# A change to a kernel

A Trainium2 kernel in raw Bass. Each change is traced through the code before it is run; then its result is given, and at the end why.

## The inputs

From the reference program:

~~~python
kernel_name = 'mk_vit_tower_d1_tok_img256_r4_2e78d6'
~~~

The reference program's inputs, by name, type and shape:

~~~text
x: float32 [4, 64, 64, 64]
L0_tok_qkv_w: float32 [192, 64]
L0_tok_qkv_b: float32 [192]
L0_tok_proj_w: float32 [64, 64]
L0_tok_proj_b: float32 [64]
L0_attn_norm_w: float32 [64]
L0_attn_in_proj_w: float32 [256, 64]
L0_attn_conv_w: float32 [128, 1, 4]
L0_attn_conv_b: float32 [128]
L0_attn_A_log: float32 [128, 16]
L0_attn_projB_w: float32 [16, 128]
L0_attn_projC_w: float32 [16, 128]
L0_attn_projDelta_w: float32 [128, 128]
L0_attn_projDelta_b: float32 [128]
L0_attn_D: float32 [128]
L0_attn_out_proj_w: float32 [64, 128]
L0_ffn_router_w1: float32 [64, 32]
L0_ffn_router_b1: float32 [32]
L0_ffn_router_w2: float32 [32, 6]
L0_ffn_router_b2: float32 [6]
L0_ffn_expert_w1: float32 [6, 64, 64]
L0_ffn_expert_b1: float32 [6, 64]
L0_ffn_expert_w2: float32 [6, 64, 64]
L0_ffn_expert_b2: float32 [6, 64]
L0_ffn_expert_w3: float32 [6, 64, 64]
L0_ffn_expert_b3: float32 [6, 64]
~~~

## The kernel

This version passes the check below. Parts that the changes do not touch are left out, as marked.

~~~python
from contextlib import ExitStack
import numpy as np
import concourse.bass as bass
from concourse import mybir
F32 = mybir.dt.float32
F32R = mybir.dt.float32r
BF16 = mybir.dt.bfloat16
ALU = mybir.AluOpType
ACT = mybir.ActivationFunctionType
X_AXIS = mybir.AxisListType.X
B, IMG, C = 4, 64, 64
HEADS, HD, WIN = 8, 8, 8
L = IMG * IMG
CH = 1024
NCH = B * L // CH
PER_IMAGE = L // CH
BAND = 512
NW = IMG // WIN
DI, NS, TAPS = 128, 16, 4
GD = 128 // NS
NU = DI // GD
E, EP, RH = 6, 3, 32
LN_EPS = 1e-5
RMS_EPS = 1.1920929e-07
SCALE = HD ** -0.5
ROOT = C ** -0.5
KEPT = [("ident", 128), ("wq", 128), ("wq2", 128), ("wk", 128), ("wk2", 128), ("wv", 128), ("bias_qk", 4),
# ... lines 28 to 32 left out
ONCE = [("bv_rep", 128), ("wp_row", 64), ("normw", 1), ("conv_in", 128), ("conv_tap", 256), ("z_in", 128),
        ("d_skip", 1), ("a_log", NU), ("rb1", 1), ("rw2", E)]
APART = [("eb3", NW * C)]
PACKED = KEPT + ONCE + APART
SELECT = [("unit_sel", 8 * 128), ("w_sel", EP * 128)]
def columns(plan):
    at, out = 0, {}
    for name, n in plan:
        out[name] = (at, at + n)
        at += n
    return out, at
COL, N_PACKED = columns(PACKED)
SEL, N_SELECT = columns(SELECT)
N_KEPT = sum(n for _, n in KEPT)
N_ONCE = sum(n for _, n in ONCE)
A_USES = [("xT", 0), ("k", 1), ("q", 0), ("k2", 1), ("q2", 0), ("v0", 0), ("v1", 1), ("S0", 0), ("S1", 0)]
for _w in range(NW):
    A_USES += [(f"P{_w}", 0)] + ([(f"S{_w + 2}", 0)] if _w + 2 < NW else [])
A_USES += [(f"T{_w}", 1) for _w in range(NW)] + [("oT", 0), ("proj", 1)]
B_USES = [(n, int(n == "z1")) for n in ("n0", "n1", "conv0", "conv1", "z0", "z1", "d0", "d1", "c0", "c1")]
PAIRED = (0, 3, 1, 4, 2, 5)
W_USES = [(f"wb_{_j}", 0) for _j in PAIRED]
G_USES = [(f"{_n}_{_e}", 0) for _e in range(EP) for _n in ("h1", "h2")]
F_USES = [(n, 0) for n in ("mo", "fT", "r", "lg", "h1_0", "h2_0", "h1_1", "h2_1", "h1_2", "h2_2", "wT", "outT", "out")]
LAYERS = ("h1_0", "h2_0", "h1_1", "h2_1", "h1_2", "h2_2")
LAYERS_PE = {15 + _i: _n for _i, _n in enumerate(LAYERS)}
LAYERS_ACT = {16 + _i: _n for _i, _n in enumerate(LAYERS)}
SLOTS = 2 * NU
AT = {"S": [9 + 2 * _w for _w in range(NW)], "max": [11 + 2 * _w for _w in range(NW)],
      "T": [12 + 2 * _w for _w in range(NW)], "P": [13 + 2 * _w for _w in range(NW)]}
class Signal:
    def __init__(self, sem, per):
        self.sem, self.per = sem, per
    def at(self, chunk, k):
        return max(chunk * self.per + k, 0)
class Use:
    def __init__(self, bank, filled, drained, index):
        self.bank, self.index = bank, index
        self.fills, self.drains = filled, drained
        self.filled, self.drained = filled.sem, drained.sem
    def opens(self, chunk):
        return self.drains.at(chunk, self.index)
    def full(self, chunk):
        return self.fills.at(chunk, self.index + 1)
    def empty(self, chunk):
        return self.drains.at(chunk, self.index + 1)
def tower(nc, x, packed, select, out):
    with ExitStack() as ctx:
        def sb(name, shape, dt=F32):
            return ctx.enter_context(nc.sbuf_tensor(name, shape, dt))
        def sem(name):
            return ctx.enter_context(nc.semaphore(name))
        def sig(name, per):
            return Signal(sem(name), per)
        psum = [ctx.enter_context(nc.psum_tensor(f"bank{i}", [128, 512], F32)) for i in range(8)]
        decay_ps, b_ps, y_ps = psum[0:2], psum[2], psum[3]
        def bank_uses(stage, uses, first):
            count = [sum(b == bank for _, b in uses) for bank in range(max(b for _, b in uses) + 1)]
            signals = [(Signal(sem(f"{stage}_filled{b}"), n), Signal(sem(f"{stage}_drained{b}"), n))
                       for b, n in enumerate(count)]
            return {name: Use(psum[first + b], *signals[b], [n for n, x in uses if x == b].index(name))
                    for name, b in uses}
        A = bank_uses("a", A_USES, 4)
        Bk = bank_uses("b", B_USES, 6)
        W = bank_uses("w", W_USES, 6)
        G = bank_uses("g", G_USES, 6)
        F = bank_uses("f", F_USES, 7)
        delta_dram = nc.dram_tensor("delta_rows", (NCH * DI, CH), F32).ap()
        xdel_dram = nc.dram_tensor("xdel_rows", (NCH * DI, CH), F32).ap()
# ... lines 102 to 107 left out
        d_col = sb("d_col", [128, 1])
        a_neg = sb("a_neg", [128, NU])
        h_bias = sb("h_bias", [128, C])
        rw2_2 = sb("rw2_2", [2 * RH, 2 * E])
# ... lines 112 to 123 left out
        att = sb("att", [128, NW, C])
        attT = xT
        hid = sb("hid", [128, NW, C])
        cen = sb("cen", [128, NW, C])
        sq = sb("sq", [128, NW, C])
        lnx = cen
        xn = sq
        h_ln = sb("h_ln", [128, 2, NW, C])
        st_a = sb("st_a", [128, 20, NW])
        xnT = sb("xnT", [128, 3 + CH])
        xz = sb("xz", [128, 2, 4, BAND])
        delta, ex_d, ln_d, xdel = (sb(n, [128, CH]) for n in ("delta", "ex_d", "ln_d", "xdel"))
        c_rep = sb("c_rep", [128, CH])
        dl = sb("dl", [128, 4, BAND])
        xd = sb("xd", [128, 8, BAND])
        hs = sb("hs", [128, 4, BAND])
        hc = sb("hc", [128, 8, BAND])
        state = sb("state", [128, NU])
        y_gated = sb("y_gated", [128, NW, 2, 64])
        h1 = sb("h1", [128, NW, C])
        fcen = sb("fcen", [128, NW, C])
        fsq = sb("fsq", [128, NW, C])
        fn = fsq
        st_f = sb("st_f", [128, 20, NW])
        rt = sb("rt", [128, 14, NW, E])
        w_parts = sb("w_parts", [128, NW, 2, E], F32R)
        fT = sb("fT", [128, 512])
        rh = sb("rh", [2 * RH, 512])
        wT = sb("wT", [4 * E, 512], F32R)
        eb3_2 = sb("eb3_2", [4 * E, 2, C])
        ew3_x = sb("ew3_x", [128, EP * C])
# ... lines 155 to 161 left out
        def col(name, a=0, b=None):
            lo, hi = COL[name]
            lo2, hi2 = lo + a, hi if b is None else lo + b
            if lo >= N_KEPT:
                return once[:, lo2 - N_KEPT:hi2 - N_KEPT]
            return wts[:, lo2:hi2]
        def rows(name, n, a=0, b=None):
            return col(name, a, b)[0:n]
        loaded, staged, placed, opened = sem("loaded"), sem("staged"), sem("placed"), sem("opened")
        setup_pe, setup_act, setup_dve, setup_pool = sem("setup_pe"), sem("setup_act"), sem("setup_dve"), sem("setup_pool")
# ... lines 172 to 176 left out
        rec_ready = sig("rec_ready", 1)
        att_ready = sig("att_ready", 1)
        ln1_dve = sig("ln1_dve", 2)
        ln1_act = sig("ln1_act", 7)
        ln1_pool = sig("ln1_pool", 15)
        tail_kept = sig("tail_kept", 1)
        silu_ready = sig("silu_ready", 1)
        soft_act = sig("soft_act", 2)
        soft_dve = sig("soft_dve", 1)
        soft_pool = sig("soft_pool", 8)
        kept = sig("kept", 32)
        dl_in = [sig(f"dl_in{i}", SLOTS // 4 * 16) for i in range(4)]
        xd_in = [sig(f"xd_in{i}", SLOTS // 8 * 16) for i in range(8)]
        b_full = sig("b_full", 2)
        decayed = sig("decayed", SLOTS)
        injected = sig("injected", SLOTS)
        scanned = sig("scanned", SLOTS)
        weighted = sig("weighted", SLOTS)
        stated = sig("stated", SLOTS // 2)
        y_quads = sig("y_quads", 8)
        gated = sig("gated", 2)
        skipped = sig("skipped", 2)
        ln2_dve = sig("ln2_dve", 2)
        ln2_act = sig("ln2_act", 4)
        ln2_pool = sig("ln2_pool", 7)
        route_dve = sig("route_dve", 12)
        route_pool = sig("route_pool", 13)
        route_act = sig("route_act", 2)
        stored = sig("stored", 16 * 16)
        def past(k):
            return k >= 0
        def group(n):
            u = n % NU
            return 4 * (u % 4) + u // 4
        def has(k):
            return 0 <= k < NCH
        def ahead(c, n, k):
            at = (c, n + k) if n + k < SLOTS else (c + 1, n + k - SLOTS)
            return at if has(at[0]) else None
        def attention_at(c, n):
            return (c + 3, n - 8) if n >= 8 else (c + 2, n + 24)
        def run(eng, body):
            for c in range(-3, NCH + 2):
                body(c, c % 2)
        block = ctx.enter_context(nc.Block())
        @block.sync
        def _(sp):
            def load(k):
                if past(k - 1):
                    sp.wait_ge(A["xT"].filled, A["xT"].full(k - 1))
                src = x[bass.ts(k, 2 * WIN), :, :].rearrange("(t i) j h -> (i j) t h", i=2)
                for half in range(2):
                    sp.dma_start(xin[:, half::2, :], src[:, 4 * half:4 * half + 4, :]).then_inc(x_in.sem, 16)
            def rows_of(dram, k, g, h):
                at = dram[bass.ds(k * DI + GD * g, GD), BAND * h:BAND * h + BAND]
                return at.unsqueeze(0).to_broadcast([NS, GD, BAND])
            def spread_delta(k, n):
                if n >= 4 or past(k - 1):
                    sp.wait_ge(decayed.sem, decayed.at(k, n - 3))
                sp.dma_start(dl[:, n % 4, :], rows_of(delta_dram, k, group(n), n // NU)).then_inc(dl_in[n % 4].sem, 16)
            def spread_xdel(k, n):
                if n == 0:
                    sp.wait_ge(kept.sem, kept.at(k, 32))
                elif n >= 8 or past(k - 1):
                    sp.wait_ge(scanned.sem, scanned.at(k, n - 7))
                sp.dma_start(xd[:, n % 8, :], rows_of(xdel_dram, k, group(n), n // NU)).then_inc(xd_in[n % 8].sem, 16)
            def heads(k, first, last):
                if first == 0:
                    sp.wait_ge(roped.sem, roped.at(k, 1))
                for i in range(first, last):
                    half, h = i % 2, HEADS // 2 + i // 2
                    p = slice(64 * half + HD * h, 64 * half + HD * h + HD)
                    sp.dma_start(k_heads[p, :, h, :], rot[p, 1, :].rearrange("p (w j) -> p w j", w=NW))\
                      .then_inc(heads_in.sem, 16)
            def queries(k):
                sp.wait_ge(roped.sem, roped.at(k, 2))
                for half in range(2):
                    p, other = slice(64 * half, 64 * half + 64), slice(64 - 64 * half, 128 - 64 * half)
                    sp.dma_start(q_diag[p, :, 64 * half:64 * half + 64],
                                 rot[other, 0, :].rearrange("p (w i) -> p w i", w=NW)).then_inc(heads_in.sem, 16)
            def keep(k, which):
                dram, src, done = ((delta_dram, delta, 6), (xdel_dram, xdel, 8))[which]
                sp.wait_ge(soft_pool.sem, soft_pool.at(k, done))
                sp.dma_start(dram[bass.ts(k, DI), :], src[:, :]).then_inc(kept.sem, 16)
            def store(k, first, last):
                if first == 0:
                    sp.wait_ge(F["out"].drained, F["out"].empty(k))
                for i in range(first, last):
                    par, r = i // WIN, i % WIN
                    dst = out[bass.ts(k * 2 + par, WIN), :, :].rearrange("i (w j) h -> i j w h", w=NW)
                    sp.dma_start(dst[r], res[8 * i:8 * i + 8, :, :]).then_inc(stored.sem, 16)
# ... lines 268 to 318 left out
                sp.dma_start(eb2_x[p, :], packed[other, lo:hi], allow_slow_non_contiguous=True).then_inc(placed, 16)
                lo, hi = COL["rw2"]
            run(sp, body)
            sp.wait_ge(stored.sem, stored.at(NCH - 1, 256))
        @block.tensor
        def _(pe):
            ident = col("ident")
            def turn(to, src, unit, waits):
                if waits:
                    return pe.matmul(to, src, unit, start=True, stop=True)
                return pe.transpose(to, src, unit)
            def spread_b(k, q, h):
                if h == 0:
                    pe.wait_ge(silu_ready.sem, silu_ready.at(k, 1))
                if h or past(k - 1):
                    pe.wait_ge(injected.sem, injected.at(k, NU * h))
                pe.matmul(b_ps[:, :], col("wb"), xz[:, q, h, :], start=True, stop=True).then_inc(b_full.sem, 1)
            def collect(k, q, quad):
                h, i = quad // 4, quad % 4
                if i == 0:
                    pe.wait_ge(skipped.sem, skipped.at(k, h + 1))
                for g in range(4):
                    n = 4 * quad + g
                    pe.wait_ge(weighted.sem, weighted.at(k, n + 1))
                    last = pe.matmul(y_ps[32 * g:32 * g + 32, :], col("y_sel", 32 * i, 32 * i + 32), hc[:, n % 8, :],
                                     start=False, stop=True, skip_group_check=True)
                last.then_inc(y_quads.sem, 1)
            def fill(use, k):
                if use.index or past(k - 1):
                    pe.wait_ge(use.drained, use.opens(k))
            def keys_queries(k, names, weights):
                uses = [A[name] for name in names]
                for use in uses:
                    fill(use, k)
                if names[0] == "k":
                    pe.wait_ge(A["xT"].drained, A["xT"].empty(k))
                for crossed, use in enumerate(uses):
                    for half in range(2):
                        p, to = slice(64 * half, 64 * half + 64), 64 * (half ^ crossed)
                        last = pe.matmul(use.bank[to:to + 64, :], col(weights[crossed], 64 * half, 64 * half + 64)[p], xT[p, :],
                                         start=True, stop=True)
                    last.then_inc(use.filled, 1)
            def attend_first(k, s):
                if s == 1:
                    keys_queries(k, ("k", "q"), ("wk", "wq"))
                if s == 3:
                    keys_queries(k, ("k2", "q2"), ("wk2", "wq2"))
                if s in AT["T"]:
                    turned(k, AT["T"].index(s))
                if s in AT["P"]:
                    values(k, AT["P"].index(s))
            def attend(k, s):
                if s == 0:
                    use = A["xT"]
                    fill(use, k)
                    pe.wait_ge(x_in.sem, x_in.at(k, 32))
                    for i in range(4):
                        last = turn(use.bank[:, 128 * i:128 * i + 128], xin[:, 2 * i:2 * i + 2, :], ident, i == 0)
                    last.then_inc(use.filled, 1)
                for v in range(2):
                    if s == 5 + v:
                        use = A[f"v{v}"]
                        fill(use, k)
                        for i in range(4):
                            w = 4 * v + i
                            for half in range(2):
                                last = pe.matmul(use.bank[64 * half:64 * half + 64, 64 * i:64 * i + 64],
                                                 xT[:, 64 * w:64 * w + 64], col("wv", 64 * half, 64 * half + 64),
                                                 start=True, stop=True)
                        last.then_inc(use.filled, 1)
                if s in AT["S"]:
                    scores(k, AT["S"].index(s))
                if s == 30:
                    use = A["oT"]
                    fill(use, k)
                    pe.wait_ge(att_ready.sem, att_ready.at(k, 1))
                    for i in range(4):
                        last = pe.transpose(use.bank[:, 128 * i:128 * i + 128], att[:, 2 * i:2 * i + 2, :], ident)
                    last.then_inc(use.filled, 1)
                if s == 31:
                    use = A["proj"]
                    fill(use, k)
                    pe.wait_ge(A["oT"].drained, A["oT"].empty(k))
                    for i in range(4):
                        last = pe.matmul(use.bank[:, 128 * i:128 * i + 128], attT[:, 128 * i:128 * i + 128], col("wp"),
                                         start=True, stop=True)
                    last.then_inc(use.filled, 1)
            def scores(k, w):
                use = A[f"S{w}"]
                fill(use, k)
                if w == 0:
                    pe.wait_ge(heads_in.sem, heads_in.at(k, 160))
                    pe.wait_ge(heads_act.sem, heads_act.at(k, HEADS // 2))
                pe.matmul(use.bank[:, :], q_diag[:, w, :], k_heads[:, w, :, :], start=True, stop=True)\
                  .then_inc(use.filled, 1)
            def turned(k, w):
                use = A[f"T{w}"]
                fill(use, k)
                pe.wait_ge(shift_ready.sem, shift_ready.at(k, w + 1))
                for hp in range(4):
                    at = slice(128 * hp, 128 * hp + 128)
                    pe.matmul(use.bank[:, at], k_heads[:, w, 2 * hp:2 * hp + 2, :], q_diag[:, w, :], start=True, stop=True)
                    last = pe.matmul(use.bank[:, at], shift[:, w % 2, 2 * hp:2 * hp + 2, :], ident_b[:, :],
                                     start=False, stop=True, skip_group_check=True)
                last.then_inc(use.filled, 1)
# ... lines 424 to 469 left out
            def from_x(k, q, name, wt, h):
                use = Bk[name]
                fill(use, k)
                pe.matmul(use.bank[:, :], col(wt), xz[:, q, h, :], start=True, stop=True).then_inc(use.filled, 1)
            def second(k, q, n):
                if n == 0:
                    if past(k - 2):
                        pe.wait_ge(W["wb_5"].drained, W["wb_5"].empty(k - 2))
                    from_x(k, q, "c1", "wc", 1)
            def experts(k, n):
                if n == 4:
                    use = F["mo"]
                    fill(use, k)
                    pe.wait_ge(gated.sem, gated.at(k, 2))
                    for w in range(NW):
                        last = pe.matmul(use.bank[:, C * w:C * w + C], y_gated[:, w, :, :], col("w_out"),
                                         start=True, stop=True)
                    last.then_inc(use.filled, 1)
                if n == 12:
                    use = F["fT"]
                    fill(use, k)
                    if has(k + 2):
                        pe.wait_ge(Bk["z1"].drained, Bk["z1"].empty(k + 2))
                    pe.wait_ge(ln2_pool.sem, ln2_pool.at(k, 7))
                    for i in range(4):
                        last = pe.transpose(use.bank[:, 128 * i:128 * i + 128], fn[:, 2 * i:2 * i + 2, :], ident)
                    last.then_inc(use.filled, 1)
                if n == 13:
                    use = F["r"]
                    fill(use, k)
                    pe.matmul(use.bank[0:2 * RH, :], col("rw1"), fT[:, :], start=True, stop=True).then_inc(use.filled, 1)
                if n == 14:
                    use = F["lg"]
                    fill(use, k)
                    for i in range(4):
                        last = pe.matmul(use.bank[:, 2 * E * i:2 * E * i + 2 * E], rh[:, 128 * i:128 * i + 128],
                                         rw2_2[:, :], start=True, stop=True)
                    last.then_inc(use.filled, 1)
                if n == 23:
                    use = F["wT"]
                    fill(use, k)
                    pe.wait_ge(route_pool.sem, route_pool.at(k, 13))
                    for i in range(4):
                        last = pe.transpose(use.bank[0:4 * E, 128 * i:128 * i + 128],
                                            w_parts[:, 2 * i:2 * i + 2, :, :].bitcast(F32), ident)
                    last.then_inc(use.filled, 1)
                if n == 26:
                    use = F["outT"]
                    fill(use, k)
                    for s in range(2):
                        pe.matmul(use.bank[64 * s:64 * s + 64, :], eb3_2[:, s, :], wT[:, :].bitcast(F32),
                                  start=True, stop=True)
                for e, slot in enumerate((27, 29, 31)):
                    if n == slot:
                        layer3(k, e)
                if n == SLOTS + 2:
                    use = F["out"]
                    fill(use, k)
                    for i in range(4):
                        last = pe.transpose(use.bank[:, 128 * i:128 * i + 128], outT[:, 128 * i:128 * i + 128], ident)
                    last.then_inc(use.filled, 1)
            def weights(k, n, before, chunk):
                if 24 <= n < 24 + 2 * EP:
                    j = PAIRED[n - 24]
                    use = W[f"wb_{j}"]
                    fill(use, k)
                    if n == 24:
                        pe.wait_ge(before.drained, before.empty(chunk))
                        pe.wait_ge(F["wT"].drained, F["wT"].empty(k))
                    pe.matmul(use.bank[:, :], w_sel[:, j, :], wT[:, :], start=True, stop=True)\
                      .then_inc(use.filled, 1)
            def layers(k, n, before):
                name = LAYERS_PE.get(n)
                if name:
                    what, e = name.split("_")
                    if what == "h1":
                        layer1(k, int(e), before)
                    else:
                        layer2(k, int(e))
            def layer1(k, e, before):
                uses = F[f"h1_{e}"], G[f"h1_{e}"]
                for use in uses:
                    fill(use, k)
                if e == 0 and before:
                    pe.wait_ge(before[0].drained, before[0].empty(before[1]))
                for s, use in enumerate(uses):
                    p, at = slice(64 * s, 64 * s + 64), 128 * (EP * s + e)
                    pe.matmul(use.bank[:, :], col("ew1", at, at + 128)[p], fT[p, :], start=True, stop=True)\
                      .then_inc(use.filled, 1)
            def layer2(k, e):
                uses = F[f"h2_{e}"], G[f"h2_{e}"]
                for use in uses:
                    fill(use, k)
                for s, use in enumerate(uses):
                    for par in range(2):
                        p, to, at = slice(64 * par, 64 * par + 64), 64 * (par ^ s), 128 * e + 64 * par
                        last = pe.matmul(use.bank[to:to + 64, :], col("ew2", at, at + 64)[p], e1[p, s, :],
                                         start=True, stop=True)
                    last.then_inc(use.filled, 1)
            def layer3(k, e):
                use = F["outT"]
                pe.wait_ge(W[f"wb_{e + EP}"].drained, W[f"wb_{e + EP}"].empty(k))
                for s in range(2):
                    w3 = ew3_x[:, C * e:C * e + C] if s else col("ew3", C * e, C * e + C)
                    last = pe.matmul(use.bank[64 * s:64 * s + 64, :], w3, ew[:, EP * s + e, :],
                                     start=False, stop=True, skip_group_check=True)
                if e == EP - 1:
                    last.then_inc(use.filled, 1)
# ... lines 578 to 606 left out
            pe.wait_ge(loaded, 32)
            pe.matmul(y_ps[:, :], ident, wts[:, 0:BAND], start=True, stop=True).then_inc(opened, 1)
            pe.matmul(b_ps[:, 0:C], rows("bv_rep", 65), rows("wp_row", 65), start=True, stop=True)\
              .then_inc(setup_pe, 1)
# ... lines 611 to 616 left out
        def _(act):
            def tables(name):
                act.preload_act_table_set(name)
            def copy(out_, in_):
                return act.activation(out_, in_, ACT.Copy)
            def decay(k, n):
                g = group(n)
                act.wait_ge(dl_in[n % 4].sem, dl_in[n % 4].at(k, 16 * (n // 4) + 16))
                if n > 1 or past(k - 1):
                    act.wait_ge(scanned.sem, scanned.at(k, n - 1))
                act.activation(decay_ps[n % 2][:, :], dl[:, n % 4, :], ACT.Exp, scale=a_neg[:, g:g + 1])\
                   .then_inc(decayed.sem, 1)
            def values_out(k, s):
# ... lines 630 to 634 left out
                if s in AT["P"]:
# ... lines 636 to 638 left out
                    if w == 0 and past(k - 1):
                        act.wait_ge(att_ready.sem, att_ready.at(k - 1, 1))
                    copy(pv[:, w, :, :], use.bank[:, 0:72].rearrange("p (h c) -> p h c", h=HEADS)).then_inc(use.drained, 1)
            def attend(k, s):
                if s == 0:
                    use = A["xT"]
                    act.wait_ge(use.filled, use.full(k))
                    copy(xT[:, :].rearrange("p (w i j) -> p w i j", w=NW, i=WIN),
                         use.bank[:, :].rearrange("p (i w j) -> p w i j", w=NW, i=WIN)).then_inc(use.drained, 1)
                for v in range(2):
                    if s == 5 + v:
                        use = A[f"v{v}"]
                        act.wait_ge(use.filled, use.full(k))
                        for half in range(2):
                            p = slice(64 * half, 64 * half + 64)
                            last = copy(v_diag[p, 4 * v:4 * v + 4, :, 9 * half:9 * half + 8],
                                        use.bank[p, 0:256].rearrange("p (w g c) -> p w g c", w=4, g=8))
                        last.then_inc(use.drained, 1)
                if s == 30:
                    use = A["oT"]
                    act.wait_ge(use.filled, use.full(k))
                    copy(attT[:, :], use.bank[:, :]).then_inc(use.drained, 1)
            def inv_root(k, st, v, which, half, to, mine, first):
                act.activation(st[:, to, :], st[:, v, :], ACT.Ln, bias=eps[:, which:which + 1]).then_inc(mine.sem, 1)
                act.activation(st[:, half, :], st[:, v, :], ACT.Identity, bias=eps[:, which + 2:which + 3], scale=-0.5)\
                   .then_inc(mine.sem, 1)
                act.wait_ge(mine.sem, mine.at(k, first))
                act.activation(st[:, to + 1, :], st[:, to, :], ACT.Exp, scale=-0.5).then_inc(mine.sem, 1)
            def normalize(k, n):
                if n == 11:
                    act.wait_ge(ln1_pool.sem, ln1_pool.at(k, 2))
                    act.activation(sq[:, :, :], cen[:, :, :], ACT.Square, scale=ROOT).then_inc(ln1_act.sem, 1)
                if n == 15:
                    act.wait_ge(ln1_dve.sem, ln1_dve.at(k, 2))
                    inv_root(k, st_a, 2, 0, 3, 4, ln1_act, 2)
                if n == 24:
                    act.wait_ge(ln1_pool.sem, ln1_pool.at(k, 8))
                    inv_root(k, st_a, 14, 1, 11, 12, ln1_act, 5)
            def prepare(k, q, n):
# ... lines 678 to 696 left out
                for h in range(2):
# ... lines 698 to 704 left out
                    if n == 6 + h:
                        use = Bk[f"z{h}"]
                        act.wait_ge(use.filled, use.full(k))
                        copy(xz[:, q, 2 + h, :], use.bank[:, :]).then_inc(use.drained, 1)
                if n == 8:
                    tables("silu_and_others")
# ... lines 711 to 713 left out
                for h in range(2):
                    if n == 10 + h:
                        use = Bk[f"d{h}"]
                        at = slice(BAND * h, BAND * h + BAND)
                        act.wait_ge(use.filled, use.full(k))
                        if h == 0 and past(k - 1):
                            act.wait_ge(soft_pool.sem, soft_pool.at(k - 1, 8))
                            act.wait_ge(kept.sem, kept.at(k - 1, 32))
                        act.activation(delta[:, at], use.bank[:, :], ACT.Relu, bias=col("delta_b"))
                        act.activation(ex_d[:, at], use.bank[:, :], ACT.Abs, bias=col("delta_b")).then_inc(use.drained, 1)
                if n == 12:
                    act.wait_ge(Bk["d1"].drained, Bk["d1"].empty(k))
                    act.activation(ex_d[:, :], ex_d[:, :], ACT.Exp, scale=-1.0).then_inc(soft_act.sem, 1)
                    act.wait_ge(soft_act.sem, soft_act.at(k, 1))
                    act.activation(ln_d[:, :], ex_d[:, :], ACT.Ln, bias=1.0).then_inc(soft_act.sem, 1)
                if n == 22:
                    rep(k, "c0", 0)
            def second(k, q, n):
                if n == 1:
                    rep(k, "c1", 1)
                if n in (4, 20):
                    skip(k, q, n // 20)
            def skip(k, q, h):
                if h or past(k - 1):
                    act.wait_ge(gated.sem, gated.at(k, h))
                else:
                    act.wait_ge(opened, 1)
                act.activation(y_ps[:, :], xz[:, q, h, :], ACT.Identity, scale=d_col[:, :]).then_inc(skipped.sem, 1)
            def rep(k, name, h):
                use = Bk[name]
                act.wait_ge(use.filled, use.full(k))
                if past(k - 1):
                    act.wait_ge(weighted.sem, weighted.at(k - 1, NU * h + NU))
                copy(c_rep[:, BAND * h:BAND * h + BAND], use.bank[:, :]).then_inc(use.drained, 1)
            def experts(k, n):
                if n == 7:
                    act.wait_ge(ln2_pool.sem, ln2_pool.at(k, 2))
                    act.activation(fsq[:, :, :], fcen[:, :, :], ACT.Square, scale=ROOT).then_inc(ln2_act.sem, 1)
                if n == 9:
                    act.wait_ge(ln2_dve.sem, ln2_dve.at(k, 2))
                    inv_root(k, st_f, 2, 0, 3, 4, ln2_act, 2)
                if n == 12:
                    use = F["fT"]
                    act.wait_ge(use.filled, use.full(k))
                    copy(fT[:, :], use.bank[:, :]).then_inc(use.drained, 1)
                if n == 13:
                    use = F["r"]
                    act.wait_ge(use.filled, use.full(k))
                    act.activation(rh[:, :], use.bank[0:2 * RH, :], ACT.Relu, bias=rb1_2[:, :]).then_inc(use.drained, 1)
                if n == 16:
                    act.wait_ge(route_pool.sem, route_pool.at(k, 1))
                    act.activation(rt[:, 2, :, :], rt[:, 1, :, :], ACT.Exp).then_inc(route_act.sem, 1)
                if n == 21:
                    act.wait_ge(route_pool.sem, route_pool.at(k, 6))
                    act.activation(st_f[:, 14, :], st_f[:, 13, :], ACT.Exp).then_inc(route_act.sem, 1)
                if n == 23:
                    use = F["wT"]
                    act.wait_ge(use.filled, use.full(k))
                    copy(wT[:, :], use.bank[0:4 * E, :]).then_inc(use.drained, 1)
                if n == SLOTS + 1:
                    use = F["outT"]
                    act.wait_ge(use.filled, use.full(k))
                    copy(outT[:, :], use.bank[:, :]).then_inc(use.drained, 1)
            def layers(k, n):
                name = LAYERS_ACT.get(n)
# ... lines 779 to 789 left out
            def heads(k, s):
                if s in (5, 6):
                    for h in (2 * s - 10, 2 * s - 9):
                        if h == 0:
                            act.wait_ge(roped.sem, roped.at(k, 1))
                        act.activation(k_heads[:, :, h, :], rot[:, 1, :].rearrange("p (w j) -> p w j", w=NW), ACT.Copy,
                                       scale=col("headmask", h, h + 1)).then_inc(heads_act.sem, 1)
            def shift_out(k, s):
                if s in AT["max"]:
                    w = AT["max"].index(s)
                    act.wait_ge(A[f"S{w}"].drained, A[f"S{w}"].empty(k))
                    copy(shift[:, w % 2, :, :], neg_max[:, w % 2, :].unsqueeze(2).to_broadcast([128, HEADS, 64]))\
                        .then_inc(shift_ready.sem, 1)
            def body(c, odd):
                for n in range(SLOTS):
# ... lines 805 to 817 left out
                    if has(c - 2):
                        experts(c - 2, SLOTS + n)
                    if has(k):
                        attend(k, s)
# ... lines 822 to 824 left out
                    if has(c + 2):
                        normalize(c + 2, n)
            act.wait_ge(loaded, 32)
            act.activation(a_neg[:, :], col("a_log"), ACT.Exp).then_inc(setup_act, 1)
            act.wait_ge(setup_act, 1)
            act.activation(a_neg[:, :], a_neg[:, :], ACT.Copy, scale=-1.0).then_inc(setup_act, 1)
            act.wait_ge(setup_act, 2)
            tables("natural_log_exp_and_others")
            act.wait_ge(placed, 192)
            act.wait_ge(setup_pool, 15)
            act.wait_ge(setup_dve, 11)
            run(act, body)
        @block.vector
        def _(dve):
            def feed(k, n):
                h = n // NU
                dve.wait_ge(xd_in[n % 8].sem, xd_in[n % 8].at(k, 16 * (n // 8) + 16))
                if n % NU == 0:
                    dve.wait_ge(b_full.sem, b_full.at(k, h + 1))
                dve.tensor_tensor(xd[:, n % 8, :], xd[:, n % 8, :], b_ps[:, :], ALU.mult).then_inc(injected.sem, 1)
            def scan(k, n):
                u = n % NU
                dve.wait_ge(injected.sem, injected.at(k, n + 1))
                dve.wait_ge(decayed.sem, decayed.at(k, n + 1))
                if n > 3 or past(k - 1):
                    dve.wait_ge(weighted.sem, weighted.at(k, n - 3))
                    dve.wait_ge(stated.sem, stated.at(k, n // 2 - 1))
                dve.tensor_tensor_scan(hs[:, n % 4, :], decay_ps[n % 2][:, :], xd[:, n % 8, :],
                                       state[:, u:u + 1], ALU.mult, ALU.add).then_inc(scanned.sem, 1)
            def gated_out(k, q, h):
                order = "p (i w j) -> p w i j"
                dve.wait_ge(y_quads.sem, y_quads.at(k, 4 * h + 4))
                if h == 0 and past(k - 1):
                    dve.wait_ge(F["mo"].filled, F["mo"].full(k - 1))
                dve.tensor_tensor(y_gated[:, :, h, :].rearrange("p w (i j) -> p w i j", i=8),
                                  y_ps[:, :].rearrange(order, i=8, w=8),
                                  xz[:, q, 2 + h, :].rearrange(order, i=8, w=8), ALU.mult)\
                   .then_inc(gated.sem, 1)
            def maxima(k, s):
                if s in AT["max"]:
                    w = AT["max"].index(s)
                    use = A[f"S{w}"]
                    dve.wait_ge(use.filled, use.full(k))
                    dve.tensor_reduce(neg_max[:, w % 2, :], use.bank[:, :].rearrange("p (h j) -> p h j", h=HEADS),
                                      X_AXIS, ALU.max, negate=True).then_inc(use.drained, 1)
            def attend(k, s):
                for at, i, name, tab, b in ((2, 1, "k", "cos", 2), (2, 0, "q", "cos", 0), (3, 3, "k2", "sin", 3), (3, 2, "q2", "sin", 1)):
                    if s == at:
                        use = A[name]
                        dve.wait_ge(use.filled, use.full(k))
                        if name == "k" and past(k - 1):
                            dve.wait_ge(heads_in.sem, heads_in.at(k - 1, 160))
                            dve.wait_ge(heads_act.sem, heads_act.at(k - 1, HEADS // 2))
                        dve.scalar_tensor_tensor(
                            out=rot[:, i, :].rearrange("p (w i) -> p w i", w=NW),
                            in0=use.bank[:, :].rearrange("p (w i) -> p w i", w=NW), scalar=col("bias_qk", b, b + 1),
                            in1=col(tab).unsqueeze(1).to_broadcast([128, NW, 64]),
                            op0=ALU.add, op1=ALU.mult).then_inc(use.drained, 1)
                if s == 29:
                    dve.wait_ge(A["P7"].drained, A["P7"].empty(k))
                    if past(k - 1):
                        dve.wait_ge(att_ready.sem, att_ready.at(k - 1, 1))
                    dve.reciprocal(rec[:, :, :].unsqueeze(3), pv[:, :, :, HD:HD + 1]).then_inc(rec_ready.sem, 1)
# ... lines 888 to 903 left out
            def prepare(k, n):
                if n == 13:
                    dve.wait_ge(soft_act.sem, soft_act.at(k, 1))
                    if past(k - 1):
                        dve.wait_ge(kept.sem, kept.at(k - 1, 32))
                    dve.tensor_scalar(xdel[:, :], ex_d[:, :], 1.0, -1.0, ALU.add, ALU.add).then_inc(soft_dve.sem, 1)
            def experts(k, q, n):
                st, done = st_f, ln2_dve
                if n == 5:
                    use = F["mo"]
                    dve.wait_ge(use.filled, use.full(k))
                    dve.wait_ge(ln1_pool.sem, ln1_pool.at(k, 15))
                    dve.tensor_tensor(h1[:, :, :], use.bank[:, :].rearrange("p (w h) -> p w h", w=NW), h_ln[:, q, :, :], ALU.add)\
                       .then_inc(use.drained, 1)
                    dve.wait_ge(F["mo"].drained, F["mo"].empty(k))
                    dve.tensor_reduce(st[:, 0, :], h1[:, :, :], X_AXIS, ALU.add).then_inc(done.sem, 1)
                if n == 8:
                    dve.wait_ge(ln2_act.sem, ln2_act.at(k, 1))
                    dve.tensor_reduce(st[:, 2, :], fsq[:, :, :], X_AXIS, ALU.add).then_inc(done.sem, 1)
                if 15 <= n < 23:
                    route(k, n)
                if 25 <= n < 25 + 2 * EP:
                    j = PAIRED[n - 25]
                    use = W[f"wb_{j}"]
                    dve.wait_ge(use.filled, use.full(k))
                    dve.tensor_tensor(ew[:, j, :], ew[:, j, :], use.bank[:, :], ALU.mult).then_inc(use.drained, 1)
                if n == SLOTS + 3:
                    use = F["out"]
                    dve.wait_ge(use.filled, use.full(k))
                    if past(k - 1):
                        dve.wait_ge(stored.sem, stored.at(k - 1, 256))
                    dve.tensor_tensor(res[:, :, :], use.bank[:, :].rearrange("p (w h) -> p w h", w=NW), h1[:, :, :],
                                      ALU.add).then_inc(use.drained, 1)
            def route(k, n):
                st, done = st_f, route_dve
                def over(src, to, op):
                    dve.tensor_reduce(st[:, to, :], rt[:, src, :, :], X_AXIS, op).then_inc(done.sem, 1)
# ... lines 941 to 997 left out
            dve.tensor_copy(d_col[:, :], col("d_skip")).then_inc(setup_dve, 1)
            dve.tensor_scalar(conv_w[:, 0, :], col("conv_in"), col("normw"), None, ALU.mult).then_inc(setup_dve, 1)
            dve.tensor_scalar(z_w[:, :], col("z_in"), col("normw"), None, ALU.mult).then_inc(setup_dve, 1)
            dve.wait_ge(setup_dve, 7)
            dve.tensor_tensor(conv_w[:, 1, :], conv_w[:, 0, :], col("conv_tap", 128, 256), ALU.mult)\
# ... lines 1003 to 1006 left out
            dve.wait_ge(setup_pe, 1)
            dve.tensor_copy(h_bias[:, :], b_ps[:, 0:C]).then_inc(setup_dve, 1)
            dve.wait_ge(setup_dve, 11)
            dve.wait_ge(setup_pool, 15)
            run(dve, body)
        @block.gpsimd
        def _(pool):
            def const(i):
                return eps[:, i:i + 1].to_broadcast([128, NW])
            def center(k, src, st, dst, done):
                pool.tensor_tensor(st[:, 1, :], st[:, 0, :], const(4), ALU.mult).then_inc(done.sem, 1)
                pool.wait_ge(done.sem, done.at(k, 1))
                pool.tensor_tensor(dst[:, :, :], src[:, :, :], st[:, 1, :].unsqueeze(2).to_broadcast([128, NW, C]),
                                   ALU.subtract).then_inc(done.sem, 1)
            def refine(k, st, w, r0, tmp, dst, done, first):
                pool.tensor_tensor(st[:, tmp, :], st[:, r0, :], st[:, r0, :], ALU.mult).then_inc(done.sem, 1)
                pool.wait_ge(done.sem, done.at(k, first + 1))
                pool.tensor_tensor(st[:, tmp + 1, :], st[:, tmp, :], st[:, w, :], ALU.mult).then_inc(done.sem, 1)
                pool.wait_ge(done.sem, done.at(k, first + 2))
                pool.tensor_tensor(st[:, tmp, :], st[:, tmp + 1, :], const(5), ALU.add).then_inc(done.sem, 1)
                pool.wait_ge(done.sem, done.at(k, first + 3))
                pool.tensor_tensor(st[:, dst, :], st[:, tmp, :], st[:, r0, :], ALU.mult).then_inc(done.sem, 1)
                pool.wait_ge(done.sem, done.at(k, first + 4))
            def scale(k, src, r, dst, done):
                pool.tensor_tensor(dst[:, :, :], src[:, :, :], r.unsqueeze(2).to_broadcast([128, NW, C]),
                                   ALU.mult).then_inc(done.sem, 1)
            def weigh(k, n):
                h = n // NU
                pool.wait_ge(scanned.sem, scanned.at(k, n + 1))
                if n % NU == 0:
                    pool.wait_ge(Bk[f"c{h}"].drained, Bk[f"c{h}"].empty(k))
                if n >= 8 or past(k - 1):
                    pool.wait_ge(y_quads.sem, y_quads.at(k, n // 4 - 1))
                pool.tensor_tensor(hc[:, n % 8, :], hs[:, n % 4, :], c_rep[:, BAND * h:BAND * h + BAND], ALU.mult)\
                    .then_inc(weighted.sem, 1)
                if n % 2:
                    u, last = n % NU, hs[:, n % 4 - 1:n % 4 + 1, BAND - 1]
                    if h == 0:
                        pool.tensor_copy(state[:, u - 1:u + 1], last).then_inc(stated.sem, 1)
                    else:
                        pool.tensor_tensor(state[:, u - 1:u + 1], last,
                                           col("keep", k + 1, k + 2).to_broadcast([128, 2]), ALU.mult)\
                            .then_inc(stated.sem, 1)
            def attend(k, s):
                for at, i, names in ((4, 1, ("k", "k2")), (4, 0, ("q", "q2"))):
                    if s == at:
                        for name in names:
                            pool.wait_ge(A[name].drained, A[name].empty(k))
                        pool.tensor_tensor(rot[:, i, :], rot[:, i, :], rot[:, 2 + i, :], ALU.add).then_inc(roped.sem, 1)
                if s == 29:
                    pool.wait_ge(rec_ready.sem, rec_ready.at(k, 1))
                    pool.tensor_tensor(att[:, :, :].rearrange("p w (h c) -> p w h c", h=HEADS), pv[:, :, :, 0:HD],
                                       rec[:, :, :].unsqueeze(3).to_broadcast([128, NW, HEADS, HD]), ALU.mult)\
                        .then_inc(att_ready.sem, 1)
            def normalize(k, n):
                if n == 10:
                    pool.wait_ge(ln1_dve.sem, ln1_dve.at(k, 1))
                    center(k, hid, st_a, cen, ln1_pool)
                if n == 23:
                    pool.wait_ge(ln1_act.sem, ln1_act.at(k, 4))
                    refine(k, st_a, 3, 5, 7, 6, ln1_pool, 2)
                    pool.tensor_tensor(st_a[:, 9, :], st_a[:, 2, :], st_a[:, 6, :], ALU.mult).then_inc(ln1_pool.sem, 1)
                    pool.wait_ge(ln1_pool.sem, ln1_pool.at(k, 7))
                    pool.tensor_tensor(st_a[:, 14, :], st_a[:, 9, :], st_a[:, 6, :], ALU.mult).then_inc(ln1_pool.sem, 1)
                    scale(k, cen, st_a[:, 6, :], lnx, ln1_pool)
                if n == 25:
# ... lines 1073 to 1075 left out
            def prepare(k, q, n):
                if n == 6:
                    if past(k - 2):
                        pool.wait_ge(F["mo"].drained, F["mo"].empty(k - 2))
                    pool.tensor_tensor(h_ln[:, q, :, :], hid[:, :, :], lnx[:, :, :], ALU.add).then_inc(ln1_pool.sem, 1)
# ... lines 1081 to 1096 left out
            def experts(k, n):
                if n == 6:
                    pool.wait_ge(ln2_dve.sem, ln2_dve.at(k, 1))
                    center(k, h1, st_f, fcen, ln2_pool)
                if n == 11:
                    pool.wait_ge(ln2_act.sem, ln2_act.at(k, 4))
                    refine(k, st_f, 3, 5, 7, 6, ln2_pool, 2)
                    scale(k, fcen, st_f[:, 6, :], fn, ln2_pool)
                route(k, n)
            def route(k, n):
                st, done = st_f, route_pool
                wide = [128, NW, E]
                def wide_of(slot):
                    return st[:, slot, :].unsqueeze(2).to_broadcast(wide)
                def step(to, a, b, op):
                    pool.tensor_tensor(to, a, b, op).then_inc(done.sem, 1)
                def after(k_done):
                    pool.wait_ge(done.sem, done.at(k, k_done))
                def row(i):
                    return rt[:, i, :, :]
# ... lines 1117 to 1123 left out
                if n == 18:
                    pool.wait_ge(route_dve.sem, route_dve.at(k, 5))
                    step(row(5), row(4), rev, ALU.mult)
                if n == 19:
                    pool.wait_ge(route_dve.sem, route_dve.at(k, 7))
                    step(row(11), row(6), eps[:, 6:7].unsqueeze(2).to_broadcast(wide), ALU.mult)
                    after(4)
                    step(row(7), row(11), row(3), ALU.add)
                if n == 20:
                    pool.wait_ge(route_dve.sem, route_dve.at(k, 9))
                    step(st[:, 13, :], st[:, 17, :], st[:, 16, :], ALU.subtract)
                    step(row(9), row(8), rev, ALU.mult)
                if n == 21:
                    pool.wait_ge(route_act.sem, route_act.at(k, 2))
                    step(st[:, 15, :], st[:, 14, :], const(7), ALU.add)
                if n == 22:
                    pool.wait_ge(route_dve.sem, route_dve.at(k, 11))
                    step(row(11), row(10), wide_of(14), ALU.mult)
                    after(9)
                    step(row(12), row(11), row(6), ALU.add)
                    after(10)
                    pool.wait_ge(route_dve.sem, route_dve.at(k, 12))
                    step(row(13), row(12), wide_of(18), ALU.mult)
                    after(11)
                    step(w_parts[:, :, 0, :], row(13), eps[:, 7:8].unsqueeze(2).to_broadcast(wide), ALU.mult)
                    after(12)
                    step(w_parts[:, :, 1, :], row(13), w_parts[:, :, 0, :].bitcast(F32), ALU.subtract)
            def body(c, odd):
                for n in range(SLOTS):
                    k, s = attention_at(c, n)
                    if has(c):
                        weigh(c, n)
                    if has(c - 1):
                        experts(c - 1, n)
                    if has(k):
                        attend(k, s)
                    if has(c + 2):
                        normalize(c + 2, n)
                    if has(c + 1):
                        prepare(c + 1, 1 - odd, n)
            pool.memset(staging[0:4 * E, :], 0.0).then_inc(setup_pool, 1)
            pool.memset(q_diag[:, :, :], 0.0).then_inc(setup_pool, 1)
            pool.memset(v_diag[:, :, :, :], 0.0).then_inc(setup_pool, 1)
            pool.memset(k_heads[:, :, :, :], 0.0).then_inc(setup_pool, 1)
            for half in range(2):
                pool.wait_ge(setup_pool, 3 + half)
                pool.memset(v_diag[64 * half:64 * half + 64, :, :, 9 * half + 8:9 * half + 9], 1.0)\
                    .then_inc(setup_pool, 1)
# ... lines 1172 to 1178 left out
def pack(v):
    w = np.zeros((128, N_PACKED), np.float32)
    s = np.zeros((128, N_SELECT), np.float32)
    def put(name, a, row=0, at=0):
        lo = COL[name][0] + at
        w[row:row + a.shape[0], lo:lo + a.shape[1]] = a
# ... lines 1185 to 1191 left out
        at = 64 * half
# ... lines 1193 to 1201 left out
    for ch in range(128):
        c = ch % HD
        ang = pos * freq[(c % 4) // 2]
        ang = np.repeat(ang, WIN) if c < 4 else np.tile(ang, WIN)
# ... lines 1206 to 1258 left out
def kernel(**inputs):
    import concourse.bacc as bacc
    from concourse.bass_utils import run_bass_kernel_spmd
    v = {name: np.ascontiguousarray(a) for name, a in inputs.items()}
    packed, select = pack(v)
    arrays = {"x": v["x"].reshape(B * IMG, IMG, C), "packed": packed, "select": select}
    nc = bacc.Bacc("TRN2", target_bir_lowering=False, num_devices=1)
    args = [nc.dram_tensor(f"in_{n}_dram", a.shape, F32, kind="ExternalInput").ap() for n, a in arrays.items()]
    out = nc.dram_tensor("out_dram", (B * IMG, IMG, C), F32, kind="ExternalOutput").ap()
    tower(nc, *args, out)
    r = run_bass_kernel_spmd(nc, [{f"in_{n}_dram": a for n, a in arrays.items()}], core_ids=[0])
    return r.results[0]["out_dram"].reshape(B, L, C)
~~~

## The check

Each version is built for the chip and then run in the instruction-level simulator with its race detector on. The run must end, and the outputs must be finite and agree with the reference within bounds. A version can fail by a data race, a semaphore race, a deadlock, NaN or inf, wrong values, a read of memory that it has not written, or a refusal by the build. The simulator fills memory that was never written with NaN and refuses most reads of bytes that still belong to an earlier tile.

## Change 1, to the kernel above

~~~diff
--- before.py
+++ after.py
@@ -60,6 +60,7 @@
 SLOTS = 2 * NU
 AT = {"S": [9 + 2 * _w for _w in range(NW)], "max": [11 + 2 * _w for _w in range(NW)],
       "T": [12 + 2 * _w for _w in range(NW)], "P": [13 + 2 * _w for _w in range(NW)]}
+POOL_UNITS = (26, 28, 29, 30, 31)
 class Signal:
     def __init__(self, sem, per):
         self.sem, self.per = sem, per
@@ -136,6 +137,7 @@
         c_rep = sb("c_rep", [128, CH])
         dl = sb("dl", [128, 4, BAND])
         xd = sb("xd", [128, 8, BAND])
+        b_sb = sb("b_sb", [128, BAND])
         hs = sb("hs", [128, 4, BAND])
         hc = sb("hc", [128, 8, BAND])
         state = sb("state", [128, NU])
@@ -189,7 +191,9 @@
         xd_in = [sig(f"xd_in{i}", SLOTS // 8 * 16) for i in range(8)]
         b_full = sig("b_full", 2)
         decayed = sig("decayed", SLOTS)
-        injected = sig("injected", SLOTS)
+        injected = sig("injected", SLOTS - len(POOL_UNITS))
+        pool_injected = sig("pool_injected", len(POOL_UNITS))
+        b_copied = sig("b_copied", 1)
         scanned = sig("scanned", SLOTS)
         weighted = sig("weighted", SLOTS)
         stated = sig("stated", SLOTS // 2)
@@ -210,6 +214,8 @@
             return 4 * (u % 4) + u // 4
         def has(k):
             return 0 <= k < NCH
+        def by_dve(n):
+            return n - sum(u < n for u in POOL_UNITS)
         def ahead(c, n, k):
             at = (c, n + k) if n + k < SLOTS else (c + 1, n + k - SLOTS)
             return at if has(at[0]) else None
@@ -331,7 +337,7 @@
                 if h == 0:
                     pe.wait_ge(silu_ready.sem, silu_ready.at(k, 1))
                 if h or past(k - 1):
-                    pe.wait_ge(injected.sem, injected.at(k, NU * h))
+                    pe.wait_ge(injected.sem, injected.at(k, by_dve(NU * h)))
                 pe.matmul(b_ps[:, :], col("wb"), xz[:, q, h, :], start=True, stop=True).then_inc(b_full.sem, 1)
             def collect(k, q, quad):
                 h, i = quad // 4, quad % 4
@@ -837,14 +843,23 @@
         @block.vector
         def _(dve):
             def feed(k, n):
+                if n in POOL_UNITS:
+                    return
                 h = n // NU
                 dve.wait_ge(xd_in[n % 8].sem, xd_in[n % 8].at(k, 16 * (n // 8) + 16))
                 if n % NU == 0:
                     dve.wait_ge(b_full.sem, b_full.at(k, h + 1))
                 dve.tensor_tensor(xd[:, n % 8, :], xd[:, n % 8, :], b_ps[:, :], ALU.mult).then_inc(injected.sem, 1)
+                if n == NU:
+                    if past(k - 1):
+                        dve.wait_ge(pool_injected.sem, pool_injected.at(k - 1, len(POOL_UNITS)))
+                    dve.tensor_copy(b_sb[:, :], b_ps[:, :]).then_inc(b_copied.sem, 1)
             def scan(k, n):
                 u = n % NU
-                dve.wait_ge(injected.sem, injected.at(k, n + 1))
+                if n in POOL_UNITS:
+                    dve.wait_ge(pool_injected.sem, pool_injected.at(k, POOL_UNITS.index(n) + 1))
+                else:
+                    dve.wait_ge(injected.sem, injected.at(k, by_dve(n + 1)))
                 dve.wait_ge(decayed.sem, decayed.at(k, n + 1))
                 if n > 3 or past(k - 1):
                     dve.wait_ge(weighted.sem, weighted.at(k, n - 3))
@@ -1047,6 +1062,11 @@
                         pool.tensor_tensor(state[:, u - 1:u + 1], last,
                                            col("keep", k + 1, k + 2).to_broadcast([128, 2]), ALU.mult)\
                             .then_inc(stated.sem, 1)
+            def feed(k, n):
+                if n == POOL_UNITS[0]:
+                    pool.wait_ge(b_copied.sem, b_copied.at(k, 1))
+                pool.wait_ge(xd_in[n % 8].sem, xd_in[n % 8].at(k, 16 * (n // 8) + 16))
+                pool.tensor_tensor(xd[:, n % 8, :], xd[:, n % 8, :], b_sb[:, :], ALU.mult).then_inc(pool_injected.sem, 1)
             def attend(k, s):
                 for at, i, names in ((4, 1, ("k", "k2")), (4, 0, ("q", "q2"))):
                     if s == at:
@@ -1153,6 +1173,8 @@
                     k, s = attention_at(c, n)
                     if has(c):
                         weigh(c, n)
+                        if n + 2 in POOL_UNITS:
+                            feed(c, n + 2)
                     if has(c - 1):
                         experts(c - 1, n)
                     if has(k):
~~~

### Trace

1. The hunks in order.
   - `POOL_UNITS = (26, 28, 29, 30, 31)`: five unit indices of the 32 slots.
   - `b_sb`: a new SBUF buffer, [128, 512] F32, 2048 bytes per partition.
   - `injected` goes from 32 to 27 per chunk. New semaphores are `pool_injected`, 5 per chunk, and `b_copied`, 1 per chunk.
   - `by_dve(n)`: the number of vector feeds with index below n.
   - PE `spread_b`: the threshold becomes `injected.at(k, by_dve(NU * h))`. It guards `b_ps`, bank 2.
   - Vector `feed`: returns for the pool units, and after unit 16 copies `b_ps` to `b_sb`.
   - Vector `scan`: picks its semaphore by unit.
   - Pool `feed`: multiplies `xd[:, n % 8, :]` by `b_sb` in place.
   - Pool `body`: calls `feed(c, n + 2)` after `weigh(c, n)`.

2. Counts. SLOTS = 2 * 16 = 32, and 32 - 5 = 27. `by_dve(0)` = 0 and `by_dve(16)` = 16. For scan 0 the target is 27k + 1. For scan 16, `by_dve(17)` = 17. For scan 25, `by_dve(26)` = 26. For scan 27, `by_dve(28)` = 28 - 1 = 27, which is the count after feeds 0..25 and 27. The chunk therefore ends at exactly 27, and chunk k + 1 unit 0 waits for 27(k + 1) + 1. Pool units 26, 28, 29, 30, 31 map to counts 1..5. Each wait names its own feed.

3. Does the pool trigger reach each unit once, in order? `n + 2 in POOL_UNITS` holds at n = 24, 26, 27, 28, 29, which feeds 26, 28, 29, 30, 31. `POOL_UNITS[0]` is 26, so the wait on `b_copied.at(k, 1)` comes with the first one.

4. Is `b_sb` written before its first read, and with the right half? The copy sits under `if n == NU`, after feed 16, whose `b_full.at(k, 2)` wait covers the second `spread_b` matmul. All pool units are at least 26, so n // 16 = 1 for each. They need the h = 1 product, which is what `b_sb` holds. The later pool feeds follow the same `b_copied` wait in program order. The first read has a writer.

5. Can the copy for chunk k overwrite `b_sb` while chunk k - 1 still reads it? The copy is preceded by `pool_injected.at(k - 1, 5)` = 5k, the completion of the last pool feed of chunk k - 1. For k = 0 nothing has read `b_sb`. The increment is attached to the pool instruction, and the GPSIMD page of the Trainium skill says completion covers all eight cores with the writes landed.

6. Can PE overwrite `b_ps` under the copy? The copy increments `b_copied`, which PE never awaits. PE waits `injected.at(k + 1, 0)` = 27(k + 1) before the next chunk's first `spread_b`. The last increments up to that value belong to feeds 17..25 and 27, which follow the copy on the vector queue. The Trainium skill's PSUM page calls that queue strict FIFO. The following feeds read the same `b_ps` on the same engine, so their completion comes after the copy's read. Between the copy and that point PE issues no `b_ps` write: the h = 1 matmul is already done, as `b_full` shows. Bank 2 thus has no PE write against the vector read. The early release is also harmless, because units 28..31 no longer touch bank 2.

7. The `xd` slots. Unit 26 uses slot 2, and units 28..31 use slots 4..7. The load is awaited by `xd_in[n % 8].at(k, 16 * (n // 8) + 16)`; with 64 per chunk, unit 26 waits 64k + 64, the fourth load into slot 2. The scan of unit 26 waits `pool_injected` 5k + 1 before reading. Who may overwrite slot 2 next? `spread_xdel(k + 1, 2)` waits `scanned.at(k + 1, -5)` = 32k + 27, which includes scan 26, which in turn waited for pool feed 26. Likewise unit 7 of the next chunk waits for 32k + 32 and covers unit 31. Unit 0 of the next chunk waits only on `kept`, but its slot 0 last held unit 24, still a vector feed, so that relation is unchanged.

8. Could a wait on `xd_in[2]` be met by a different load, since vector now skips unit 26? The next increment of that semaphore comes from a load after scan 26, hence after the pool's own wait. Vector's next wait on it is 64(k + 1) + 16, higher than all of chunk k. The only increments able to reach each value are the named ones.

9. Does the new wait from scan to pool close a cycle?
   - Pool at n = 24: `weigh` waits scan 24, then feed 26 needs load 26 and the copy. Load 26 waits `scanned` 32k + 19, scan 18. Scan 26 waits that feed.
   - n = 26: `weigh` needs scan 26, already released by feed 26; feed 28 follows and releases scan 28. Scan 27 depends on vector feed 27.
   - n = 27: scan 27, then feed 29. n = 28: scan 28, then feed 30. n = 29: scan 29, then feed 31, then scan 31.

   Each pool feed stands two scans ahead of its reader, so the direct chain runs forward. The copy's wait on chunk k - 1's feeds looks back only: the last of those feeds trails scan 29 of chunk k - 1, and they need nothing from feed 16 of chunk k.

10. Is there a longer cycle? Scan 28 now needs Pool slots 24 and 25 to be finished, where it formerly needed only `weighted.at(k, 25)`, weigh 24. Printed Pool work there: `normalize` at n = 25 (its wait is left out), while experts end at n = 22 and `attend` acts at n = 5 and 12. ACT at n = 24 runs `inv_root`, waiting on `ln1_pool` 8 from Pool slot 23, so it was already released. Printed ACT work at that slot holds no wait on scan 28. The vector, ACT and SP `body` lookaheads are left out, and so are the pool `prepare` steps; nothing printed closes a loop.

11. Operand legality. The pool instruction takes `xd` and `b_sb`, both SBUF, so no PSUM operand reaches GPSIMD. All shapes are [128, 512] F32. In-place elementwise work stays on each core's own partitions. The vector copy has a single PSUM source and a 4-byte SBUF destination. No vector instruction gains two SBUF inputs from different quadrants. Port sharing with GPSIMD costs time only.

12. Pool neighbours. `weigh` at n = 24 writes `hc` and at n = 27, 29 also `state`; feed writes only `xd`. Neither reads the other's output, so the absence of a barrier between Q7 cores does not matter. The numerical product is the same F32 multiply by the same values.

13. Space grows by 2 KiB per partition. The total cannot be formed, since `wts`, `once`, `ew`, `pv` and others are in left-out lines. Two more semaphores join a list that the printed lines place under the 256 on the core, of which some are reserved.

14. Weighing. The riskiest new access is the `b_ps` read by the unit-16 copy against the next chunk's PE write. It is closed by `pe.wait_ge(injected.sem, injected.at(k, by_dve(NU * h)))`, whose count needs vector feeds behind the copy. The `b_sb` reuse is closed by `pool_injected.at(k - 1, len(POOL_UNITS))`. The residual risks are an unseen lookahead in a body and the space total. The forecast is a pass.

Verdict before the run: it passes the check (chance of passing: 85 in 100).

### Result

The version passed the check. It also gave the right result on a Trainium2 chip.

## Why change 1 passed

A near version failed with a data race:

~~~text
PsumBankConflict: PSUM bank conflict (core 0): Activation READ(bank2) and the earlier DVE READ(bank2) both use PSUM bank 2, partitions 0-31, and nothing orders them: the earlier instruction is DVE instruction #103 and engine Activation is only synchronized with DVE instructions through #102.
Prior Instruction I-14076 : DVE TensorTensor wait:S[xd_in3]>=48 out=[dt.float32@xd_set+1536:[[4096, 128], [1, 512]]] in=[dt.float32@xd_set+1536:[[4096, 128], [1, 512]], dt.float32@bank2_set:[[512, 128], [1, 512]]] op=AluOpType.mult  update:S[injected]++1
[cut]
~~~

From that version to this one:

~~~diff
--- before.py
+++ after.py
@@ -61,5 +61,5 @@
 AT = {"S": [9 + 2 * _w for _w in range(NW)], "max": [11 + 2 * _w for _w in range(NW)],
       "T": [12 + 2 * _w for _w in range(NW)], "P": [13 + 2 * _w for _w in range(NW)]}
-POOL_UNITS = (24, 26, 28, 30)
+POOL_UNITS = (26, 28, 29, 30, 31)
 class Signal:
     def __init__(self, sem, per):
@@ -339,6 +339,4 @@
                 if h or past(k - 1):
                     pe.wait_ge(injected.sem, injected.at(k, by_dve(NU * h)))
-                if h == 0 and past(k - 1):
-                    pe.wait_ge(b_copied.sem, b_copied.at(k - 1, 1))
                 pe.matmul(b_ps[:, :], col("wb"), xz[:, q, h, :], start=True, stop=True).then_inc(b_full.sem, 1)
             def collect(k, q, quad):
@@ -742,9 +740,4 @@
                 if n in (4, 20):
                     skip(k, q, n // 20)
-                if n == 17:
-                    act.wait_ge(b_full.sem, b_full.at(k, 2))
-                    if past(k - 1):
-                        act.wait_ge(pool_injected.sem, pool_injected.at(k - 1, len(POOL_UNITS)))
-                    copy(b_sb[:, :], b_ps[:, :]).then_inc(b_copied.sem, 1)
             def skip(k, q, h):
                 if h or past(k - 1):
@@ -858,4 +851,8 @@
                     dve.wait_ge(b_full.sem, b_full.at(k, h + 1))
                 dve.tensor_tensor(xd[:, n % 8, :], xd[:, n % 8, :], b_ps[:, :], ALU.mult).then_inc(injected.sem, 1)
+                if n == NU:
+                    if past(k - 1):
+                        dve.wait_ge(pool_injected.sem, pool_injected.at(k - 1, len(POOL_UNITS)))
+                    dve.tensor_copy(b_sb[:, :], b_ps[:, :]).then_inc(b_copied.sem, 1)
             def scan(k, n):
                 u = n % NU
@@ -1177,6 +1174,6 @@
                     if has(c):
                         weigh(c, n)
-                        if n + 3 in POOL_UNITS:
-                            feed(c, n + 3)
+                        if n + 2 in POOL_UNITS:
+                            feed(c, n + 2)
                     if has(c - 1):
                         experts(c - 1, n)
~~~

The easiest place to break was the new second read of `b_ps`, which is PSUM bank 2. The passing version issues `dve.tensor_copy(b_sb[:, :], b_ps[:, :])` from `feed`, on the same engine as the multiplies that read that bank, so these reads are not by two different engines.

The near version made the copy on Activation at `n == 17`. Its waits, `b_full.at(k, 2)` and the previous chunk's `pool_injected`, show that the h = 1 matmul is done, and through PE's own wait that feeds 0 to 15 are, but order nothing against vector feeds 16 and later. The message names DVE instruction #103. Its `wait:S[xd_in3]>=48` and offset 1536 = 3 * 512 give slot 3, so unit 19 of chunk 0, a vector multiply reading bank 2. Activation is synchronized only through #102.

The deciding rule stands in the message and in the Trainium skill's PSUM page: two different engines may not access one bank and quadrant at once, reads against reads included.

Moving the copy also replaces the removed PE wait on `b_copied`. The next chunk's `spread_b` needs `injected` at 27(k + 1), and feeds 17 to 25 and 27 come behind the copy on the vector queue. Reuse of `b_sb` is held by `pool_injected.at(k - 1, len(POOL_UNITS))`. The near version's changed unit list and feed distance are not named by the message; their separate effect is not run.

The trace in hindsight. Step 6 decided it, through the vector queue and the 27(k + 1) threshold; steps 5 and 7 close the buffer reuse. One detail of step 10 is false: before the change scan 28 did not need only `weighted.at(k, 25)`. It also waited for `stated.at(k, n // 2 - 1)`, count 13, which comes from the state multiply at Pool slot 25. The new wait therefore adds only the rest of Pool slot 25, weigh 26 and feed 28. The step's conclusion was not harmed. Step 6 weighed the copy against PE writes and did not spell out that a copy on another engine would collide with vector reads. Step 10 rested on left-out bodies and pool `prepare`; step 13 rested on a space total and a semaphore count that were never formed. Step 7 left the unit 0 load as "unchanged" without an ordering line. The pass settles that the build fits and that the inputs run without deadlock. The chip's right result separately supports the version on hardware.

To carry over. When a change adds another reader of a PSUM bank, check it against other engines' reads as well as writes; placing the copy on the engine that already reads the bank keeps the two reads from being by different engines, and the writer must then be ordered behind the copy, for example by a wait on the copy's own increment or on that of a compute instruction behind it on that engine.
